# A change to a kernel

A Trainium2 kernel in raw Bass. Each change is traced through the code before it is run; then its result is given, and at the end why.

## The inputs

From the reference program:

~~~python
kernel_name = 'mk_decoder_preln_d1_seqx_r8_c416c8'
~~~

The reference program's inputs, by name, type and shape:

~~~text
x: float32 [64, 64, 128]
ctx_1024: float32 [64, 64, 128]
mask_BxSxS2_if1: int32 [64, 64, 64]
L0_attn_wq: float32 [128, 128]
L0_attn_bq: float32 [128]
L0_attn_wk: float32 [128, 128]
L0_attn_bk: float32 [128]
L0_attn_wv: float32 [128, 128]
L0_attn_bv: float32 [128]
L0_attn_wo: float32 [128, 128]
L0_attn_bo: float32 [128]
L0_xattn_qw: float32 [128, 128]
L0_xattn_qb: float32 [128]
L0_xattn_kw: float32 [128, 128]
L0_xattn_kb: float32 [128]
L0_xattn_vw: float32 [128, 128]
L0_xattn_vb: float32 [128]
L0_xattn_ow: float32 [128, 128]
L0_xattn_ob: float32 [128]
L0_ffn_centroids: float32 [8, 128]
L0_ffn_ln_g: float32 [8, 128]
L0_ffn_ln_b: float32 [8, 128]
L0_ffn_w1: float32 [8, 512, 128]
L0_ffn_b1: float32 [8, 512]
L0_ffn_w2: float32 [8, 128, 512]
L0_ffn_b2: float32 [8, 128]
~~~

## The kernel

This version passes the check below. Parts that the changes do not touch are left out, as marked.

~~~python
import concourse.bass as bass
from concourse import mybir
from contextlib import ExitStack
B, S, D, H = 64, 64, 128, 16
HD = D // H
E, F = 8, 512
P = 128
T = B * S
NT = T // P
CHUNK = 512
UNITS = CHUNK // P
SEQS = CHUNK // S
NCH = T // CHUNK
GROUPS = 4
GH = H // GROUPS
PAIRS = H // 2
STK = 96
FC = F // P
FT = 40
EPS = 1e-5
MASKED = -2.0 ** 40
SCALE = HD ** -0.5
WCOLS = F + F + FC + D
PH = 4
ITERS = NCH // 2
C_ID, C_TRI, C_COS, C_SIN = 0, 128, 256, 320
# ... lines 27 to 32 left out
def decoder_layer(nc, x, ctx_in, mask_q, mask_k, wts, bias_cols, bv_cols, bo_rows, consts, centro, ln_g, ln_b,
# ... lines 34 to 37 left out
    with es:
        def sb(name, shape, dt=f32):
            return es.enter_context(nc.sbuf_tensor(name, shape, dt))
        def sem(name):
            return es.enter_context(nc.semaphore(name))
# ... lines 43 to 45 left out
        ident = cst[:, C_ID:C_ID + P]
        tri = cst[:, C_TRI:C_TRI + P]
        negid = sb("negid", [P, P], bf16)
        idb = sb("idb", [P, P], bf16)
# ... lines 50 to 56 stand in the diff
        bvc = sb("bvc", [P, 2])
        bor = sb("bor", [1, 2, D])
        bo_eff = sb("bo_eff", [P, 2, D])
        cT = sb("cT", [P, E])
        lng = sb("lng", [P, E])
        lnb = sb("lnb", [P, E])
        w1raw = sb("w1raw", [P, E, F])
        wpack = sb("wpack", [P, E, WCOLS])
        b1raw = sb("b1raw", [P, E, FC])
# ... lines 66 to 69 left out
        stack_mem = sb("stack_mem", [P, 3 * GROUPS * CHUNK], f16)
        *qs, ks = [stack_mem[0:STK, i * GROUPS * CHUNK:(i + 1) * GROUPS * CHUNK].rearrange("p (g t) -> p g t", g=GROUPS)
                   for i in range(3)]
        kbd_mem = [sb(f"kbd{i}", [P, GROUPS * GH * CHUNK], f16) for i in range(2)]
        kbd = [m[0:STK, :].rearrange("p (g b s t) -> p g b s t", g=GROUPS, b=SEQS, s=GH) for m in kbd_mem]
        v9 = [sb(f"v9_{i}", [P, SEQS, PAIRS, 2, HD + 1]) for i in range(2)]
        mraw = [sb(f"mraw{i}", [P, 2, UNITS, S], i32) for i in range(2)]
        madd = [sb(f"madd{i}", [P, 2, UNITS, S], bf16) for i in range(2)]
# ... lines 78 to 84 stand in the diff
        cxT = sb("cxT", [P, SEQS, 2, S])
        t_sin = [sb(f"t_sin{i}", [P, CHUNK]) for i in range(2)]
# ... lines 87 to 89 left out
        mx = [sb(f"mx{i}", [P, H], bf16) for i in range(2)]
        prob = [sb(f"prob{i}", [P, PAIRS * S]) for i in range(4)]
# ... lines 92 to 98 stand in the diff
                size *= d
# ... lines 100 to 115 stand in the diff
        sel = late_sb(0, NT)
        oh = late_sb(1, E, NT)
        pre = late_sb(1, E, NT)
# ... lines 119 to 133 left out
        hT = [late_sb(i, FC, P) for i in range(2)]
        yt = [late_sb(0, D) for i in range(4)]
        bank = [es.enter_context(nc.psum_tensor(f"bank{i}", [P, 512], f32)) for i in range(8)]
# ... lines 137 to 143 stand in the diff
        bo_mm, bo_done = sem("bo_mm"), sem("bo_done")
        spare, ln_own, ln_stats, rstd_own, rstd_ok = sem("spare"), sem("ln_own"), sem("ln_stats"), sem("rstd_own"), sem("rstd_ok")
        xn_ok, xb_ok = sem("xn_ok"), sem("xb_ok")
        p_mm, p_read = sem("p_mm"), [sem("p_read0"), sem("p_read1")]
        rope_ok, hi_ok, lo_ok = sem("rope_ok"), sem("hi_ok"), sem("lo_ok")
        kbd_ok = sem("kbd_ok")
        a_mm, mx_ok, b_mm, exp_ok, pv_mm = sem("a_mm"), sem("mx_ok"), sem("b_mm"), sem("exp_ok"), sem("pv_mm")
        rden_ok, on_ok, ot_mm, ot_ok, wo_mm, res_ok = (sem("rden_ok"), sem("on_ok"), sem("ot_mm"), sem("ot_ok"),
# ... lines 152 to 158 stand in the diff
        zeroed, scattered, scaled = sem("zeroed"), sem("scattered"), sem("scaled")
        wb_in = [sem(f"wb_in{r}") for r in range(4)]
        xt_in = [sem(f"xt_in{r}") for r in range(4)]
        yt_out = [sem(f"yt_out{r}") for r in range(4)]
        xtT_mm, xtT_ok, h_mm, relu_act, relu_dve, y_mm, y_ok = (sem("xtT_mm"), sem("xtT_ok"), sem("h_mm"), sem("relu_act"),
# ... lines 164 to 176 stand in the diff
        CROSS_ITEMS = [n for step in STEPS_CROSS for part in step for n in part]
        def items(k):
            return SELF_ITEMS if k % PH < 2 else CROSS_ITEMS
# ... lines 180 to 185 stand in the diff
            return place(k, item) % 2
        def written(it, k, item):
            return it * BODY_USES + (place(k, item) + 1)
        def earlier_read(it, k, item):
            return it * (BODY_USES // 2) + place(k, item) // 2
        def read_out(it, k, item):
            return it * (BODY_USES // 2) + (place(k, item) // 2 + 1)
        block = es.enter_context(nc.Block())
        @block.sync
        def _(sp):
# ... lines 196 to 209 left out
            sp.dma_start(bvc[:, :], bv_cols).then_inc(w_in, 16)
            sp.dma_start(bor[:, :, :], bo_rows).then_inc(w_in, 16)
            load_x(1 * CHUNK, 1)
            load_ctx(0 * CHUNK, 2)
# ... lines 214 to 223 stand in the diff
                             w2t[e, :, :].rearrange("(c p) d -> p c d", p=P)).then_inc(ffw_in, 16)
                sp.dma_start(wpack[:, e, 2 * F + FC:WCOLS], b2[e:e + 1, :].to_broadcast([P, D])).then_inc(ffw_in, 16)
            with sp.Fori(0, ITERS - 1) as it:
                for k in range(2):
                    row = ((it + 1) * 2 + k) * CHUNK
                    sp.wait_ge(xn_ok, it * PH + (k + 3))
                    load_x(row, k)
                    sp.wait_ge(p_mm, written(it, k + 2, "C"))
# ... lines 232 to 241 stand in the diff
                col = sp.snap(expert * WCOLS)
                sp.dma_start(xt[r][:, :], xs_dram[bass.ds(row, P), :]).then_inc(xt_in[r], 16)
                sp.dma_start(wb[r][:, :], wflat[:, bass.ds(col, WCOLS)]).then_inc(wb_in[r], 16)
# ... lines 245 to 252 left out
            with sp.Fori(0, FT // FU - 1) as i:
                store_and_load(i, False)
            store_and_load(FT // FU - 1, True)
# ... lines 256 to 266 stand in the diff
                self_attn = k % PH < 2
                src = xnT if self_attn else cxT
                if name == "T":
                    pe.wait_ge(xn_ok, it * PH + (k + 1))
                    for u in range(UNITS):
                        last = nc.tensor.transpose(bk[:, u * P:(u + 1) * P], xn[:, u, :], ident)
# ... lines 273 to 283 left out
                elif name in ("V0", "V1"):
                    for j in range(4):
                        seq = 4 * int(name[1]) + j
                        last = nc.tensor.matmul(bk[:, j * D:(j + 1) * D], src[:, seq, :, :].rearrange("p a s -> p (a s)"),
                                                w[:, WV if self_attn else XV, :], start=True, stop=True)
                else:
                    if name == "K":
                        for n in ("T",) if self_attn else ("T", "C"):
                            pe.wait_ge(p_read[pbank(k, n)], read_out(it, k, n))
                    wi = {"Q": WQ, "Qr": WQR, "K": WK, "Kr": WKR}[name] if self_attn else {"Q": XQ, "K": XK}[name]
# ... lines 294 to 299 stand in the diff
                    pe.wait_ge(madd_ok, it * 2 + (k - 1))
# ... lines 301 to 352 left out
            def out_transpose(it, k, u):
                pe.wait_ge(on_ok, it * UB + (k * UNITS + u + 1 + START))
                pe.wait_ge(res_ok, it * UB + (k * UNITS + u + START))
                nc.tensor.transpose(bankY[:, 0:P], on[:, :, :].rearrange("p h d -> p (h d)"), ident).then_inc(ot_mm, 1)
            def out_project(it, k, u):
                pe.wait_ge(ot_ok, it * UB + (k * UNITS + u + 1))
# ... lines 359 to 367 stand in the diff
            for a in range(2):
                nc.tensor.matmul(bankY[:, a * P:(a + 1) * P], bvc[:, a:a + 1].broadcast_to([P, P]), w[:, WO if a == 0 else XO, :],
                                 start=True, stop=False)
                last = nc.tensor.matmul(bankY[:, a * P:(a + 1) * P], ones[0:1, :], bor[0:1, a, :], start=False, stop=True)
            last.then_inc(bo_mm, 1)
            for name in items(0):
# ... lines 374 to 422 stand in the diff
                             start=True, stop=True).then_inc(rank_mm, 1)
# ... lines 424 to 457 left out
        def _(act):
# ... lines 459 to 465 stand in the diff
            def copy_rows(it, k, name, dst):
                act.wait_ge(p_mm, written(it, k, name))
                nc.scalar.activation(dst[:, :, :, :], bankP[pbank(k, name)][:, :].rearrange("p (b s) -> p b s", b=SEQS)
                                     .unsqueeze(2).broadcast_to([P, SEQS, 2, S]), ACT.Copy).then_inc(p_read[pbank(k, name)], 1)
# ... lines 470 to 476 stand in the diff
                    bias = bcol[:, 5 - part:6 - part]
                    act.wait_ge(p_mm, written(it, k, name))
                    nc.scalar.activation(phi[part][:, :], bk[:, :], ACT.Identity, bias=bias).then_inc(hi_ok, 1)
                    act.wait_ge(lo_ok, it * (PH * 2) + (k * 2 - 1 + part))
                    nc.scalar.activation(p32[part][:, :], bk[:, :], ACT.Identity, bias=bias).then_inc(p_read[pbank(k, name)], 1)
            def values(it, k, name):
                bk, j = bankP[pbank(k, name)], int(name[1])
# ... lines 484 to 487 left out
                for t in range(2):
                    half = slice(t * S, (t + 1) * S)
                    ins = nc.scalar.activation(v9[k % 2][half, 4 * j:4 * j + 4, :, t, 0:HD], src[half, :, :, t, :], ACT.Copy)
                ins.then_inc(p_read[pbank(k, name)], 1)
            def stack(it, k, name):
                bk, g = bankP[pbank(k, name)], int(name[2])
# ... lines 494 to 499 stand in the diff
                nc.scalar.activation(prob[(2 * u + b) % 4][:, :], bankB[b][:, :], ACT.Exp, scale=SCALE).then_inc(exp_ok, 1)
            def copy_out_t(it, k, u):
                act.wait_ge(ot_mm, it * UB + (k * UNITS + u + 1 + START))
                nc.scalar.activation(onT[:, :], bankY[:, 0:P], ACT.Copy).then_inc(ot_ok, 1)
            def prepare(it, k, names):
                for name in names:
                    if name == "T":
                        copy_rows(it, k, name, xnT)
                    elif name == "C":
                        copy_rows(it, k, name, cxT)
                    elif name in ("K", "Q"):
# ... lines 511 to 548 stand in the diff
                for j in range(FU):
                    act.wait_ge(xtT_mm, i * FU + (j + 1))
                    act.wait_ge(h_mm, i * FU + (max(j - 1, 0) + START))
# ... lines 552 to 559 left out
        def _(dve):
# ... lines 561 to 579 left out
            for part, blocks in enumerate((((0, 2), (1,)), ((0, 1), (2,)))):
                for hl in range(2):
                    for blk in blocks[hl]:
                        ins = nc.vector.tensor_copy(sel16[:, part, hl, :, 32 * blk:32 * blk + 32],
                                                    ident.rearrange("p (g r) -> p g r", g=GROUPS))
            ins.then_inc(setup_dve, 1)
            def rows(k, u):
                return (xin if k % PH < 2 else x1)[k % 2][:, u, :]
# ... lines 588 to 594 stand in the diff
                if u == UNITS - 1:
# ... lines 596 to 602 stand in the diff
            def norm(it, k):
                if k > 0:
                    dve.wait_ge(p_mm, written(it, k - 1, "T"))
                dve.wait_ge(rstd_ok, it * PH + (k + 1))
                for u in range(UNITS):
                    ins = nc.vector.tensor_scalar(xn[:, u, :], rows(k, u), mv[:, u, 0:1], rstd[:, u:u + 1], ALU.subtract, ALU.mult)
                ins.then_inc(xn_ok, 1)
# ... lines 610 to 621 left out
            def mask_terms(it, k):
                dve.wait_ge(m_in[k % 2], it * 32 + 32)
                dve.wait_ge(b_mm, it * 2 * UB + ((k - 1) * 2 * UNITS + START))
                nc.vector.tensor_scalar(madd[k % 2][:, :, :, :], mraw[k % 2][:, :, :, :], 0.0, MASKED, ALU.is_equal, ALU.mult)\
                    .then_inc(madd_ok, 1)
            def mask_keys(it, k):
                for name in ("SK2", "SK3"):
                    dve.wait_ge(p_read[pbank(k, name)], read_out(it, k, name))
                if k > 0:
                    dve.wait_ge(b_mm, it * 2 * UB + ((k - 1) * 2 * UNITS + START))
                for s in range(GH):
                    nc.vector.tensor_scalar(kbd[k % 2][:, :, :, s, :], ks[:, :, :].rearrange("p g (b t) -> p g b t", b=SEQS), cst[0:STK, C_MASK + s:C_MASK + s + 1],
                                            None, ALU.mult).then_inc(kbd_ok, 1)
            def maxima(it, k, u):
                if k > 0 or u > 0:
                    dve.wait_ge(b_mm, it * 2 * UB + (2 * (k * UNITS + u) - 2 + START))
                for h in range(2):
                    dve.wait_ge(a_mm, it * 2 * UB + (2 * (k * UNITS + u) + h + 1))
                    nc.vector.tensor_reduce(mx[u % 2][:, 8 * h:8 * h + 8], bankA[h][:, :].rearrange("p (h t) -> p h t", t=S),
                                            AX.X, ALU.max).then_inc(mx_ok, 1)
            def normalise(it, k, u):
                dve.wait_ge(pv_mm, it * 2 * UB + (2 * (k * UNITS + u) + 2 + PV0))
                o9 = bankO[:, 0:H * 9].rearrange("p (h d) -> p h d", h=H)
                nc.vector.reciprocal(rden[:, :], o9[:, :, HD]).then_inc(rden_ok, 1)
                dve.wait_ge(rden_ok, it * UB + (k * UNITS + u + 1))
                dve.wait_ge(ot_mm, it * UB + (k * UNITS + u + START))
                nc.vector.tensor_tensor(on[:, :, :], o9[:, :, 0:HD], rden[:, :].unsqueeze(2).broadcast_to([P, H, HD]),
                                        ALU.mult).then_inc(on_ok, 1)
            def residual(it, k, u):
                dve.wait_ge(wo_mm, it * UB + (k * UNITS + u + 1))
                if u == 0:
                    dve.wait_ge(xb_ok, it * PH + (k + 1))
                if k % PH < 2:
                    dst = x1[k % 2][:, u, :]
                else:
                    dst = x2[:, bass.ds(it * (2 * UNITS) + ((k % 2) * UNITS + u), 1), :].rearrange("p a d -> p (a d)")
                nc.vector.tensor_tensor(dst, bankY[:, P:2 * P], xb[k % 2][:, u, :], ALU.add).then_inc(res_ok, 1)
            for u in range(UNITS):
                row_stats(0, 0, u)
            moments(0, 0)
            norm(0, 0)
            for name in ("K", "Kr", "Q", "Qr"):
# ... lines 664 to 736 stand in the diff
            chained(nc.vector.tensor_tensor(eq[:, :, :], eq[:, :, :], cst[:, C_RANK:C_RANK + E].unsqueeze(1).broadcast_to([P, NT, E]),
                                            ALU.mult))
            chained(nc.vector.tensor_reduce(sel[:, :], eq[:, :, :], AX.X, ALU.max))
# ... lines 740 to 759 left out
            chained(nc.vector.tensor_tensor(geq[:, :, :], cst[:, C_IOTA:C_IOTA + FT].unsqueeze(2).broadcast_to([P, FT, E]),
                                            tinc[:, :].unsqueeze(1).broadcast_to([P, FT, E]), ALU.is_ge))
# ... lines 762 to 767 stand in the diff
            dve.sem_inc(relu_dve, Y0)
            dve.sem_inc(y_ok, Y0)
            def hidden(i, j):
                dve.wait_ge(h_mm, i * FU + (j + 1 + START))
                dve.wait_ge(y_mm, i * FU + (j - 1 + Y0))
                for c in range(2, FC):
                    ins = nc.vector.tensor_scalar(hT[j % 2][:, c, :], bankP[j % 2][:, (c - 2) * P:(c - 1) * P],
# ... lines 775 to 781 left out
            with dve.Fori(0, FT // FU) as i:
                for j in range(FU):
                    hidden(i, j)
# ... lines 785 to 794 stand in the diff
            UB = PH * UNITS
            pool.sem_inc(base_ok, START)
            nc.gpsimd.memset(minus_half[:, :], -0.5)
# ... lines 798 to 817 left out
            def low(it, k, part):
                name = "KQ"[part]
                if k % PH < 2:
                    pool.wait_ge(p_read[pbank(k, name + "r")], read_out(it, k, name + "r"))
                    if k > 0:
                        pool.wait_ge(lo_ok, it * (PH * 2) + (k * 2 - 1 + part))
                    nc.gpsimd.tensor_tensor(p32[part][:, :], p32[part][:, :], t_sin[part][:, :], ALU.add).then_inc(rope_ok, 1)
                    pool.wait_ge(hi_ok, it * (PH * 2) + (k * 2 + part + 1))
                else:
                    pool.wait_ge(p_read[pbank(k, name)], read_out(it, k, name))
                nc.gpsimd.tensor_tensor(plo[part][:, :], p32[part][:, :], phi[part][:, :], ALU.subtract).then_inc(lo_ok, 1)
            pool.wait_ge(bo_done, 1)
# ... lines 830 to 867 stand in the diff
                    .then_inc(scattered, 16)
# ... lines 869 to 883 left out
    bq, bk = a["L0_attn_bq"], a["L0_attn_bk"]
# ... lines 885 to 917 left out
~~~

## The check

Each version is built for the chip and then run in the instruction-level simulator with its race detector on. The run must end, and the outputs must be finite and agree with the reference within bounds. A version can fail by a data race, a semaphore race, a deadlock, NaN or inf, wrong values, a read of memory that it has not written, or a refusal by the build. The simulator fills memory that was never written with NaN and refuses most reads of bytes that still belong to an earlier tile. The race detector takes semaphore waits and drains, with what follows from them, as order. Queue order serves between TensorE's matmuls and transposes, except in the row-tile case below; on another engine it does not order a compute instruction's write after an earlier compute instruction's read, whatever the distance. It also counts as data races, when nothing orders them, two engines on one PSUM bank and 32-partition quadrant, reads included; two matmuls from different row tiles of one tiling mode into one bank and quadrant; and two Pool instructions in which different Q7 cores both read or both write the same 16 partitions, the cores being counted from each operand's start partition. A wait on an engine's compute instruction covers its earlier compute instructions. Most reads of SBUF or PSUM bytes last written under another tensor's name are refused, padding included.

## Change 1, to the kernel above

~~~diff
--- before.py
+++ after.py
@@ -50,7 +50,7 @@
         dupid = [sb(f"dupid{b}", [P, 2, S], bf16) for b in range(2)]
         sel16 = sb("sel16", [P, 2, 2, GROUPS, STK], f16)
         ones = sb("ones", [P, P])
-        minus_half = sb("minus_half", [P, NT])
+        minus_half = sb("minus_half", [P, UNITS])
         eps_col = sb("eps_col", [P, UNITS])
         w = sb("w", [P, 10, P])
         bcol = sb("bcol", [P, 6])
@@ -78,7 +78,7 @@
         stats = sb("stats", [P, UNITS, 6])
         mv = sb("mv", [P, UNITS, 2])
         ve = sb("ve", [P, UNITS])
-        scratch = sb("scratch", [P, 1])
+        scratch = sb("scratch", [P, 3])
         rstd = sb("rstd", [P, UNITS])
         xn = sb("xn", [P, UNITS, D])
         xnT = sb("xnT", [P, SEQS, 2, S])
@@ -92,7 +92,8 @@
         rden = sb("rden", [P, H])
         on = sb("on", [P, H, HD])
         onT = sb("onT", [P, P])
-        late = [stack_mem[:, :].bitcast(f32), kbd_mem[1][:, 2 * WCOLS:].bitcast(f32)]
+        late = [stack_mem[:, :].bitcast(f32), kbd_mem[1][:, 2 * WCOLS:].bitcast(f32),
+                w1raw[:, :, :].rearrange("p e f -> p (e f)")]
         def late_sb(i, *dims):
             size = 1
             for d in dims:
@@ -100,16 +101,15 @@
             got, late[i] = late[i][:, 0:size], late[i][:, size:]
             return got if len(dims) == 1 else got.rearrange("p (a b) -> p a b", a=dims[0])
         x2 = sb("x2", [P, NT, D])
-        base = w1raw[:, :, :].rearrange("p e f -> p (e f)").rearrange("p (t d) -> p t d", d=D)
         xhat = sb("xhat", [P, NT, D])
-        stat3 = late_sb(0, NT, 6)
-        mv3 = sb("mv3", [P, NT, 2])
-        r1 = sb("r1", [P, NT])
-        r2 = sb("r2", [P, NT])
-        rtmp = sb("rtmp", [P, NT])
-        xl = [late_sb(0, D) for i in range(4)]
-        xlT = [late_sb(0, P) for i in range(4)]
-        aff = late_sb(1, NT, E)
+        stat3 = sb("stat3", [P, UNITS, 6])
+        mv3 = sb("mv3", [P, UNITS, 2])
+        r1 = sb("r1", [P, UNITS])
+        r2 = sb("r2", [P, UNITS])
+        rtmp = sb("rtmp", [P, UNITS])
+        xl = late_sb(2, UNITS, D)
+        xlT = late_sb(2, UNITS, P)
+        aff = late_sb(2, NT, E)
         amax = late_sb(0, NT)
         alpha = late_sb(0, NT)
         eq = late_sb(1, NT, E)
@@ -137,7 +137,7 @@
         bankA, bankB, bankO, bankY, bankP = bank[0:2], bank[2:4], bank[4], bank[5], bank[6:8]
         w_in, x_in, c_in = sem("w_in"), [sem("x_in0"), sem("x_in1")], [sem("c_in0"), sem("c_in1")]
         m_in, madd_ok = [sem("m_in0"), sem("m_in1")], sem("madd_ok")
-        ffw_in = sem("ffw_in")
+        ffw_in, w1_in = sem("ffw_in"), sem("w1_in")
         sel_zero = sem("sel_zero")
         setup_dve, setup_pool = sem("setup_dve"), sem("setup_pool")
         v9_zero, v9_ok = sem("v9_zero"), sem("v9_ok")
@@ -152,7 +152,7 @@
                                                        sem("wo_mm"), sem("res_ok"))
         b1_mm, b1_ok = sem("b1_mm"), sem("b1_ok")
         mv3_own, mv3_ok, r_own, r_ok = sem("mv3_own"), sem("mv3_ok"), sem("r_own"), sem("r_ok")
-        xl_ok, xlT_mm, xlT_ok, aff_mm, aff_ok = sem("xl_ok"), sem("xlT_mm"), sem("xlT_ok"), sem("aff_mm"), sem("aff_ok")
+        xl_ok = sem("xl_ok")
         xhat_ok, base_ok = sem("xhat_ok"), sem("base_ok")
         route, amax_ok, sig_ok, oh_ok, rank_mm, rank_ok, et_ok = (sem("route"), sem("amax_ok"), sem("sig_ok"), sem("oh_ok"),
                                                                   sem("rank_mm"), sem("rank_ok"), sem("et_ok"))
@@ -164,13 +164,14 @@
                                                                 sem("relu_dve"), sem("y_mm"), sem("y_ok"))
         yg_in = [sem(f"yg_in{c}") for c in range(NT // 4)]
         out_ok, out_done = sem("out_ok"), sem("out_done")
+        B1_COL = H * (HD + 1)
         FU = 8
         wflat = wpack[:, :, :].rearrange("p e c -> p (e c)")
         START = 1
         EXP0, PV0 = 2, 4
-        XLT0, AFF0, AFM0, XT0, RELU0, Y0 = 2, 2, 4, 2, 2, 4
-        STEPS_SELF = [[[], []], [["T"], ["K", "Kr"]], [["Q", "Qr"], ["SK0", "SK1", "SK2", "SK3"]],
-                      [["SQ0", "SQ1", "SQ2", "SQ3"], ["V0", "V1"]]]
+        XT0, RELU0, Y0 = 2, 2, 4
+        STEPS_SELF = [[[], []], [["T"], ["K", "Kr"]], [["Q", "Qr"], ["L", "SK0", "SK1", "SK2", "SK3"]],
+                      [["A", "SQ0", "SQ1", "SQ2", "SQ3"], ["V0", "V1"]]]
         STEPS_CROSS = [[[], []], [["T", "C"], ["K"]], [["Q"], ["SK0", "SK1", "SK2", "SK3"]],
                        [["SQ0", "SQ1", "SQ2", "SQ3"], ["V0", "V1"]]]
         SELF_ITEMS = [n for step in STEPS_SELF for part in step for n in part]
@@ -180,6 +181,12 @@
         def step_items(k, u, after):
             return (STEPS_SELF if k % PH < 2 else STEPS_CROSS)[u][after]
         BODY_USES = 2 * len(SELF_ITEMS) + 2 * len(CROSS_ITEMS)
+        def finish_place(it, k, name):
+            if isinstance(it, int) and it == ITERS - 1:
+                return PH, {"L": "T", "A": "K"}[name] if k < PH else {"L": "Kr", "A": "Q"}[name]
+            return k + 1, name
+        def finished(it, k):
+            return it * 2 + (k - 2)
         def place(k, item):
             return sum(len(items(j)) for j in range(k)) + items(k).index(item)
         def pbank(k, item):
@@ -214,10 +221,10 @@
             load_ctx(1 * CHUNK, 3)
             load_masks(0 * CHUNK, 2)
             load_masks(1 * CHUNK, 3)
-            sp.dma_start(cT[:, :], centro).then_inc(ffw_in, 16)
-            sp.dma_start(lng[:, :], ln_g).then_inc(ffw_in, 16)
-            sp.dma_start(lnb[:, :], ln_b).then_inc(ffw_in, 16)
-            sp.dma_start(w1raw[:, :, :], w1t.rearrange("e d f -> d e f")).then_inc(ffw_in, 16)
+            sp.dma_start(cT[:, :], centro).then_inc(w1_in, 16)
+            sp.dma_start(lng[:, :], ln_g).then_inc(w1_in, 16)
+            sp.dma_start(lnb[:, :], ln_b).then_inc(w1_in, 16)
+            sp.dma_start(w1raw[:, :, :], w1t.rearrange("e d f -> d e f")).then_inc(w1_in, 16)
             sp.dma_start(b1raw[:, :, :], b1c).then_inc(ffw_in, 16)
             for e in range(E):
                 sp.dma_start(wpack[:, e, F:2 * F].rearrange("p (c d) -> p c d", c=FC),
@@ -232,10 +239,11 @@
                     load_ctx(row, k + 2)
                     sp.wait_ge(madd_ok, it * 2 + (k + 1))
                     load_masks(row, k + 2)
-            sp.wait_ge(ffw_in, 16 * (5 + 2 * E))
+            sp.wait_ge(ffw_in, 16 * (1 + 2 * E))
             sp.wait_ge(scaled, 1)
             sp.wait_ge(scattered, 16 * NT)
             sp.wait_ge(et_ok, 1)
+            sp.wait_ge(b1_ok, 1)
             def load_tile(tile, r):
                 row = sp.snap(tile * P)
                 expert = sp.value_load(et[0:1, bass.ds(tile, 1)], min_val=0, max_val=E - 1)
@@ -256,11 +264,19 @@
             for c in range(NT // 4):
                 sp.wait_ge(out_ok, 4 * c + 4)
                 sp.dma_start(out[c * CHUNK:(c + 1) * CHUNK, :].rearrange("(u p) d -> p u d", p=P),
-                             base[:, 4 * c:4 * c + 4, :]).then_inc(out_done, 16)
+                             x2[:, 4 * c:4 * c + 4, :]).then_inc(out_done, 16)
             sp.wait_ge(out_done, 16 * (NT // 4))
         @block.tensor
         def _(pe):
             def item(it, k, name):
+                if name in "LA":
+                    if k > PH - 1:
+                        (transpose_rows if name == "L" else affinity)(it, k - 1)
+                    else:
+                        pe.wait_ge(p_read[pbank(k, name)], earlier_read(it, k, name))
+                        pe.sem_inc(p_read[pbank(k, name)], 1)
+                        pe.sem_inc(p_mm, 1)
+                    return
                 par, bk = k % 2, bankP[pbank(k, name)]
                 if place(k, name) > 1 or k > 0:
                     pe.wait_ge(p_read[pbank(k, name)], earlier_read(it, k, name))
@@ -294,6 +310,23 @@
                     last = nc.tensor.matmul(bk[:, :].rearrange("p (b s) -> p b s", b=SEQS), w[:, wi, :], (xnT if name[0] == "Q" else src)[:, :, 0, :], start=True, stop=True)
                 last.then_inc(p_mm, 1)
             UB = PH * UNITS
+            def bank_for(it, k, name):
+                kk, nm = finish_place(it, k, name)
+                pe.wait_ge(p_read[pbank(kk, nm)], earlier_read(it, kk, nm))
+                return bankP[pbank(kk, nm)]
+            def transpose_rows(it, k):
+                bk = bank_for(it, k, "L")
+                pe.wait_ge(xl_ok, finished(it, k))
+                for u in range(UNITS):
+                    last = nc.tensor.transpose(bk[:, u * P:(u + 1) * P], xl[:, u, :], ident)
+                last.then_inc(p_mm, 1)
+            def affinity(it, k):
+                bk = bank_for(it, k, "A")
+                kl, nl = finish_place(it, k, "L")
+                pe.wait_ge(p_read[pbank(kl, nl)], read_out(it, kl, nl))
+                for u in range(UNITS):
+                    last = nc.tensor.matmul(bk[:, u * E:(u + 1) * E], xlT[:, u, :], cT[:, :], start=True, stop=True)
+                last.then_inc(p_mm, 1)
             def scores(it, k, u):
                 par = k % 2
                 if u == 0 and k % PH > 1:
@@ -359,9 +392,8 @@
                 nc.tensor.matmul(bankY[:, P:2 * P], onT[:, :], w[:, WO if k % PH < 2 else XO, :],
                                  start=True, stop=True).then_inc(wo_mm, 1)
             pe.sem_inc(pv_mm, PV0)
-            for s in (ot_mm, b_mm, xlT_mm, h_mm):
+            for s in (ot_mm, b_mm, h_mm):
                 pe.sem_inc(s, START)
-            pe.sem_inc(aff_mm, AFM0)
             pe.sem_inc(y_mm, Y0)
             pe.wait_ge(w_in, 80)
             pe.wait_ge(setup_dve, 8)
@@ -374,49 +406,42 @@
                 item(0, 0, name)
             scores(0, 0, 0)
             pe.wait_ge(bo_done, 1)
-            def body(it, last):
-                for k in range(PH):
-                    for u in range(UNITS):
-                        first, final = k == 0 and u == 0, k == PH - 1 and u == UNITS - 1
-                        pk, pu = (k, u - 1) if u else (k - 1, UNITS - 1)
-                        scores_t(it, k, u, 0)
-                        if not first:
-                            out_transpose(it, pk, pu)
-                        scores_t(it, k, u, 1)
-                        if not first:
-                            out_project(it, pk, pu)
-                        ahead = not (last and k == PH - 1)
-                        for name in step_items(k + 1, u, 0) if ahead else ():
-                            item(it, k + 1, name)
-                        if not (last and final):
-                            scores(it, k + (u + 1) // UNITS, (u + 1) % UNITS)
-                        attend(it, k, u)
-                        for name in step_items(k + 1, u, 1) if ahead else ():
-                            item(it, k + 1, name)
-                out_transpose(it, PH - 1, UNITS - 1)
-                out_project(it, PH - 1, UNITS - 1)
-            with pe.Fori(0, ITERS - 1) as it:
-                body(it, False)
-            body(ITERS - 1, True)
-            pe.wait_ge(ffw_in, 16 * (5 + 2 * E))
-            pe.wait_ge(res_ok, NT * 2 + START)
+            pe.wait_ge(w1_in, 64)
             for e in range(E):
                 for c in range(FC):
-                    last = nc.tensor.matmul(bankY[:, e * FC + c:e * FC + c + 1], w1raw[:, e, c * P:(c + 1) * P], lnb[:, e:e + 1],
-                                            start=True, stop=True)
+                    last = nc.tensor.matmul(bankO[:, B1_COL + e * FC + c:B1_COL + e * FC + c + 1],
+                                            w1raw[:, e, c * P:(c + 1) * P], lnb[:, e:e + 1], start=True, stop=True)
             last.then_inc(b1_mm, 1)
-            def affinity(i, j):
-                pe.wait_ge(xlT_ok, i * 4 + (j + 1 + XLT0))
-                pe.wait_ge(aff_ok, i * 4 + (j - 1 + AFF0))
-                nc.tensor.matmul(bankB[j % 2][:, 0:E], xlT[j][:, :], cT[:, :], start=True, stop=True).then_inc(aff_mm, 1)
-            with pe.Fori(0, NT // 4) as i:
-                for j in range(4):
-                    pe.wait_ge(xl_ok, i * 4 + (j + 1))
-                    pe.wait_ge(xlT_ok, i * 4 + (j - 1 + XLT0))
-                    nc.tensor.transpose(bankA[j % 2][:, 0:P], xl[j][:, :], ident).then_inc(xlT_mm, 1)
-                    if j > 0:
-                        affinity(i, j - 1)
-                affinity(i, 3)
+            def phase(it, k, last=False):
+                for u in range(UNITS):
+                    ahead = not last
+                    scores_t(it, k, u, 0)
+                    if k or u:
+                        out_transpose(it, *((k, u - 1) if u else (k - 1, UNITS - 1)))
+                    scores_t(it, k, u, 1)
+                    if k or u:
+                        out_project(it, *((k, u - 1) if u else (k - 1, UNITS - 1)))
+                    if last and u == 3:
+                        affinity(it, k)
+                    for name in step_items(k + 1, u, 0) if ahead else ():
+                        item(it, k + 1, name)
+                    if ahead or u < UNITS - 1:
+                        scores(it, k + (u + 1) // UNITS, (u + 1) % UNITS)
+                    attend(it, k, u)
+                    if last and u == 2:
+                        transpose_rows(it, k)
+                    for name in step_items(k + 1, u, 1) if ahead else ():
+                        item(it, k + 1, name)
+            phase(0, 0)
+            with pe.Fori(0, ITERS - 1) as it:
+                for k in range(1, PH + 1):
+                    phase(it, k)
+            for k in range(1, PH):
+                phase(ITERS - 1, k, k == PH - 1)
+            out_transpose(ITERS - 1, PH - 1, UNITS - 1)
+            out_project(ITERS - 1, PH - 1, UNITS - 1)
+            transpose_rows(ITERS - 1, PH)
+            affinity(ITERS - 1, PH)
             pe.wait_ge(oh_ok, 1)
             nc.tensor.matmul(bankP[0][:, 0:E * NT], tri, oh[:, :, :].rearrange("p e t -> p (e t)"), start=True, stop=True)
             nc.tensor.matmul(bankP[1][:, 0:E * NT], ones[:, :], oh[:, :, :].rearrange("p e t -> p (e t)"),
@@ -459,7 +484,6 @@
             UB = PH * UNITS
             act.sem_inc(xhat_ok, START)
             act.sem_inc(exp_ok, EXP0)
-            act.sem_inc(xlT_ok, XLT0)
             act.sem_inc(xtT_ok, XT0)
             act.sem_inc(relu_act, RELU0)
             act.wait_ge(w_in, 80)
@@ -470,7 +494,7 @@
             def high(it, k, part):
                 name = "KQ"[part]
                 if k % PH < 2:
-                    act.wait_ge(rope_ok, it * 4 + (2 * (k if k < PH else 2) + part + 1))
+                    act.wait_ge(rope_ok, it * 4 + (2 * (k if k < 2 else k - 2) + part + 1))
                     nc.scalar.activation(phi[part][:, :], p32[part][:, :], ACT.Copy).then_inc(hi_ok, 1)
                 else:
                     bk = bankP[pbank(k, name)]
@@ -494,6 +518,11 @@
                 act.wait_ge(p_mm, written(it, k, name))
                 nc.scalar.activation((ks if name[1] == "K" else qs[k % 2])[:, g, :], bk[0:STK, :], ACT.Copy)\
                     .then_inc(p_read[pbank(k, name)], 1)
+            def copy_rows_t(it, k):
+                kk, nm = finish_place(it, k, "L")
+                act.wait_ge(p_mm, written(it, kk, nm))
+                nc.scalar.activation(xlT[:, :, :].rearrange("p a d -> p (a d)"), bankP[pbank(kk, nm)][:, :], ACT.Copy)\
+                    .then_inc(p_read[pbank(kk, nm)], 1)
             def exps(it, k, u, b):
                 act.wait_ge(b_mm, it * 2 * UB + (2 * (k * UNITS + u) + b + 1 + START))
                 act.wait_ge(pv_mm, it * 2 * UB + (2 * (k * UNITS + u) + b - 3 + PV0))
@@ -511,38 +540,44 @@
                         high(it, k, 0 if name == "K" else 1)
                     elif name[0] == "S":
                         stack(it, k, name)
+                    elif name == "L" and k > PH - 1:
+                        copy_rows_t(it, k - 1)
                     elif name in ("V0", "V1"):
                         values(it, k, name)
             act.wait_ge(bo_mm, 1)
             nc.scalar.activation(bo_eff[:, :, :].rearrange("p a d -> p (a d)"), bankY[:, 0:2 * P], ACT.Copy).then_inc(bo_done, 1)
             act.wait_ge(v9_ok, 1)
             prepare(0, 0, items(0))
-            def body(it, last):
-                for k in range(PH):
-                    for u in range(UNITS):
-                        first = k == 0 and u == 0
-                        ahead = not (last and k == PH - 1)
-                        exps(it, k, u, 0)
-                        if ahead and u == 2:
-                            prepare(it, k + 1, ["K"])
-                        if not first:
-                            copy_out_t(it, *((k, u - 1) if u else (k - 1, UNITS - 1)))
-                        exps(it, k, u, 1)
-                        if ahead:
-                            prepare(it, k + 1, [n for after in range(2) for n in step_items(k + 1, u, after) if n != "K"])
-                copy_out_t(it, PH - 1, UNITS - 1)
+            def expert_rows(it, k):
+                for u in range(UNITS):
+                    ins = nc.scalar.activation(
+                        xhat[:, bass.ds(it * (2 * UNITS) + ((k - 3) * UNITS + u), 1), :].rearrange("p a d -> p (a d)"),
+                        xl[:, u, :], ACT.Copy, scale=r2[:, u:u + 1])
+                ins.then_inc(xhat_ok, 1)
+            def phase(it, k, last=False):
+                for u in range(UNITS):
+                    ahead = not last
+                    exps(it, k, u, 0)
+                    if ahead and u == 2:
+                        prepare(it, k + 1, ["K"])
+                    if k or u:
+                        copy_out_t(it, *((k, u - 1) if u else (k - 1, UNITS - 1)))
+                    exps(it, k, u, 1)
+                    if last and u == 2:
+                        copy_rows_t(it, k)
+                    if ahead:
+                        prepare(it, k + 1, [n for after in range(2) for n in step_items(k + 1, u, after) if n != "K"])
+                    if k > 2 and u == 3:
+                        expert_rows(it, k)
+            phase(0, 0)
             with act.Fori(0, ITERS - 1) as it:
-                body(it, False)
-            body(ITERS - 1, True)
-            act.wait_ge(r_ok, 1)
-            with act.Fori(0, NT // 4) as i:
-                for j in range(4):
-                    act.wait_ge(xlT_mm, i * 4 + (j + 1 + START))
-                    act.wait_ge(aff_mm, i * 4 + (j - 3 + AFM0))
-                    nc.scalar.activation(xlT[j][:, :], bankA[j % 2][:, 0:P], ACT.Copy).then_inc(xlT_ok, 1)
-                    act.wait_ge(xl_ok, i * 4 + (j + 1))
-                    nc.scalar.activation(xhat[:, bass.ds(i * 4 + j, 1), :].rearrange("p a d -> p (a d)"), xl[j][:, :], ACT.Copy,
-                                         scale=r2[:, bass.ds(i * 4 + j, 1)]).then_inc(xhat_ok, 1)
+                for k in range(1, PH + 1):
+                    phase(it, k)
+            for k in range(1, PH):
+                phase(ITERS - 1, k, k == PH - 1)
+            copy_out_t(ITERS - 1, PH - 1, UNITS - 1)
+            copy_rows_t(ITERS - 1, PH)
+            expert_rows(ITERS - 1, PH)
             act.wait_ge(amax_ok, 1)
             nc.scalar.activation(alpha[:, :], amax[:, :], ACT.Exp, scale=-1.0).then_inc(sig_ok, 1)
             with act.Fori(0, FT // FU) as i:
@@ -588,7 +623,7 @@
             def row_stats(it, k, u):
                 if k % PH < 2:
                     if u == 0:
-                        dve.wait_ge(x_in[k % 2], it * 16 + (16 if k < PH else 32))
+                        dve.wait_ge(x_in[k % 2], it * 16 + (k // PH + 1) * 16)
                 else:
                     dve.wait_ge(res_ok, it * UB + ((k - 2) * UNITS + u + 1 + START))
                 ins = nc.vector.bn_stats(stats[:, u, :], rows(k, u))
@@ -596,7 +631,7 @@
                     ins.then_inc(ln_own, 1)
             def moments(it, k):
                 dve.wait_ge(ln_own, it * PH + (k + 1))
-                nc.vector.memset(scratch[:, :], 0.0).then_inc(spare, 1)
+                nc.vector.memset(scratch[:, 0:1], 0.0).then_inc(spare, 1)
                 for u in range(UNITS):
                     ins = nc.vector.bn_aggr(mv[:, u, :], stats[:, u, :])
                 ins.then_inc(ln_stats, 1)
@@ -664,73 +699,92 @@
                 rotate(0, 0, name)
             mask_keys(0, 0)
             maxima(0, 0, 0)
-            def body(it, last):
-                for k in range(PH):
-                    for u in range(UNITS):
-                        ahead = not (last and k == PH - 1)
-                        if k or u:
-                            pk, pu = (k, u - 1) if u else (k - 1, UNITS - 1)
-                            residual(it, pk, pu)
-                            if pk % PH < 2:
-                                row_stats(it, pk + 2, pu)
-                        if ahead:
-                            if u == 0:
-                                if (k + 1) % PH < 2:
-                                    for v in range(UNITS):
-                                        row_stats(it, k + 1, v)
-                                moments(it, k + 1)
-                            if u == 1 and (k + 1) % PH > 1:
-                                mask_terms(it, k + 1)
-                            if u == 2 and (k + 1) % PH < 2:
-                                rotate(it, k + 1, "Q")
-                                rotate(it, k + 1, "Qr")
-                            if u == UNITS - 1:
-                                mask_keys(it, k + 1)
-                        if not (last and k == PH - 1 and u == UNITS - 1):
-                            maxima(it, k + (u + 1) // UNITS, (u + 1) % UNITS)
-                        normalise(it, k, u)
-                        if ahead:
-                            if u == 0:
-                                norm(it, k + 1)
-                            if u == 1 and (k + 1) % PH < 2:
-                                rotate(it, k + 1, "K")
-                                rotate(it, k + 1, "Kr")
-                residual(it, PH - 1, UNITS - 1)
+            def out_stats(it, k, u):
+                dve.wait_ge(res_ok, it * UB + (k * UNITS + u + 1 + START))
+                nc.vector.memset(scratch[:, 1:2], 0.0).then_inc(spare, 1)
+                ins = nc.vector.bn_stats(stat3[:, u, :], x2[:, bass.ds(it * (2 * UNITS) + ((k % 2) * UNITS + u), 1), :]
+                                         .rearrange("p a d -> p (a d)"))
+                if u == UNITS - 1:
+                    ins.then_inc(mv3_own, 1)
+            def out_moments(it, k):
+                dve.wait_ge(mv3_own, finished(it, k))
+                nc.vector.memset(scratch[:, 2:3], 0.0).then_inc(spare, 1)
+                for u in range(UNITS):
+                    ins = nc.vector.bn_aggr(mv3[:, u, :], stat3[:, u, :])
+                ins.then_inc(mv3_ok, 1)
+            def third_norm(it, k):
+                dve.wait_ge(b1_mm, 1)
+                dve.wait_ge(scaled, 1)
+                dve.wait_ge(xhat_ok, finished(it, k) - 1 + START)
+                dve.wait_ge(base_ok, finished(it, k) - 1 + START)
+                dve.wait_ge(r_ok, finished(it, k))
+                for u in range(UNITS):
+                    ins = nc.vector.tensor_scalar(xl[:, u, :], x2[:, bass.ds(it * (2 * UNITS) + ((k - 3) * UNITS + u), 1), :]
+                                                  .rearrange("p a d -> p (a d)"), mv3[:, u, 0:1], r1[:, u:u + 1],
+                                                  ALU.subtract, ALU.mult)
+                ins.then_inc(xl_ok, 1)
+            def copy_affinity(it, k):
+                kk, nm = finish_place(it, k, "A")
+                dve.wait_ge(p_mm, written(it, kk, nm))
+                nc.vector.tensor_copy(aff[:, bass.ds(it * (2 * UNITS) + (k - 3) * UNITS, UNITS), :],
+                                      bankP[pbank(kk, nm)][:, 0:UNITS * E].rearrange("p (u e) -> p u e", e=E))\
+                    .then_inc(p_read[pbank(kk, nm)], 1)
+            def finish_unit(it, pk, pu):
+                residual(it, pk, pu)
+                if pk % PH < 2:
+                    row_stats(it, pk + 2, pu)
+                else:
+                    out_stats(it, pk, pu)
+            def phase(it, k, last=False):
+                for u in range(UNITS):
+                    ahead = not last
+                    if k or u:
+                        finish_unit(it, *((k, u - 1) if u else (k - 1, UNITS - 1)))
+                    if k > 2 and u == 3:
+                        copy_affinity(it, k)
+                    if ahead:
+                        if u == 0:
+                            if (k + 1) % PH < 2:
+                                for v in range(UNITS):
+                                    row_stats(it, k + 1, v)
+                            moments(it, k + 1)
+                        if u == 1 and (k + 1) % PH > 1:
+                            mask_terms(it, k + 1)
+                        if u == 2 and (k + 1) % PH < 2:
+                            rotate(it, k + 1, "Q")
+                            rotate(it, k + 1, "Qr")
+                        if u == UNITS - 1:
+                            mask_keys(it, k + 1)
+                    if k > 2 and u == 0:
+                        out_moments(it, k)
+                    if ahead or u < UNITS - 1:
+                        maxima(it, k + (u + 1) // UNITS, (u + 1) % UNITS)
+                    if k > 2 and u == 2:
+                        third_norm(it, k)
+                    normalise(it, k, u)
+                    if ahead:
+                        if u == 0:
+                            norm(it, k + 1)
+                        if u == 1 and (k + 1) % PH < 2:
+                            rotate(it, k + 1, "K")
+                            rotate(it, k + 1, "Kr")
+            phase(0, 0)
             with dve.Fori(0, ITERS - 1) as it:
-                body(it, False)
-            body(ITERS - 1, True)
-            dve.wait_ge(res_ok, 2 * NT + START)
-            for t in range(NT):
-                ins = nc.vector.bn_stats(stat3[:, t, :], x2[:, t, :])
-            ins.then_inc(mv3_own, 1)
-            dve.wait_ge(mv3_own, 1)
-            for t in range(NT):
-                ins = nc.vector.bn_aggr(mv3[:, t, :], stat3[:, t, :])
-            ins.then_inc(mv3_ok, 1)
-            dve.wait_ge(b1_mm, 1)
-            nc.vector.tensor_tensor(wpack[:, :, 2 * F:2 * F + FC], bankY[:, 0:E * FC].rearrange("p (e c) -> p e c", e=E),
-                                    b1raw[:, :, :], ALU.add).then_inc(b1_ok, 1)
-            dve.sem_inc(aff_ok, AFF0)
-            dve.wait_ge(r_ok, 1)
-            with dve.Fori(0, NT // 4) as i:
-                for j in range(4):
-                    one = bass.ds(i * 4 + j, 1)
-                    dve.wait_ge(xlT_mm, i * 4 + START)
-                    dve.wait_ge(xhat_ok, i * 4 + START)
-                    dve.wait_ge(base_ok, i * 4 + START)
-                    nc.vector.tensor_scalar(xl[j][:, :], x2[:, one, :].rearrange("p a d -> p (a d)"),
-                                            mv3[:, one, 0:1].rearrange("p a d -> p (a d)"), r1[:, one],
-                                            ALU.subtract, ALU.mult).then_inc(xl_ok, 1)
-                for j in range(4):
-                    dve.wait_ge(aff_mm, i * 4 + (j + 1 + AFM0))
-                    nc.vector.tensor_copy(aff[:, bass.ds(i * 4 + j, 1), :].rearrange("p a d -> p (a d)"),
-                                          bankB[j % 2][:, 0:E]).then_inc(aff_ok, 1)
+                for k in range(1, PH + 1):
+                    phase(it, k)
+            for k in range(1, PH):
+                phase(ITERS - 1, k, k == PH - 1)
+            finish_unit(ITERS - 1, PH - 1, UNITS - 1)
+            out_moments(ITERS - 1, PH)
+            third_norm(ITERS - 1, PH)
+            copy_affinity(ITERS - 1, PH)
             step = [0]
             def chained(ins):
                 step[0] += 1
                 ins.then_inc(route, 1)
                 dve.wait_ge(route, step[0])
-            dve.wait_ge(aff_ok, NT + AFF0)
+            kk, nm = finish_place(ITERS - 1, PH, "A")
+            dve.wait_ge(p_read[pbank(kk, nm)], read_out(ITERS - 1, kk, nm))
             nc.vector.tensor_reduce(amax[:, :], aff[:, :, :], AX.X, ALU.max).then_inc(amax_ok, 1)
             dve.wait_ge(amax_ok, 1)
             chained(nc.vector.tensor_tensor(eq[:, :, :], aff[:, :, :], amax[:, :].unsqueeze(2).broadcast_to([P, NT, E]), ALU.is_ge))
@@ -762,6 +816,8 @@
             chained(nc.vector.tensor_reduce(etf[:, :], geq[:, :, :], AX.X, ALU.add))
             chained(nc.vector.tensor_scalar(etf[:, :], etf[:, :], float(E - 1), None, ALU.min))
             nc.vector.tensor_copy(et[:, :], etf[:, :]).then_inc(et_ok, 1)
+            nc.vector.tensor_tensor(wpack[:, :, 2 * F:2 * F + FC], bankO[:, B1_COL:B1_COL + E * FC].rearrange("p (e c) -> p e c", e=E),
+                                    b1raw[:, :, :], ALU.add).then_inc(b1_ok, 1)
             dve.wait_ge(sig_ok, 1)
             chained(nc.vector.tensor_scalar(amax[:, :], alpha[:, :], 1.0, None, ALU.add))
             chained(nc.vector.reciprocal(alpha[:, :], amax[:, :]))
@@ -785,10 +841,9 @@
                     if j > 0:
                         result(i, j - 1)
                 result(i, FU - 1)
-            dve.wait_ge(base_ok, NT + START)
             for t in range(NT):
                 dve.wait_ge(yg_in[t // 4], 64)
-                nc.vector.scalar_tensor_tensor(base[:, t, :], xhat[:, t, :], alpha[:, t:t + 1], base[:, t, :],
+                nc.vector.scalar_tensor_tensor(x2[:, t, :], xhat[:, t, :], alpha[:, t:t + 1], x2[:, t, :],
                                                ALU.mult, ALU.add).then_inc(out_ok, 1)
         @block.gpsimd
         def _(pool):
@@ -830,38 +885,48 @@
             prepare_rows(0, 0)
             low(0, 0, 0)
             low(0, 0, 1)
-            pool.wait_ge(ffw_in, 16 * (5 + 2 * E))
+            pool.wait_ge(w1_in, 64)
             for e in range(E):
                 last = nc.gpsimd.tensor_tensor(wpack[:, e, 0:F], w1raw[:, e, :], lng[:, e:e + 1].broadcast_to([P, F]), ALU.mult)
             last.then_inc(scaled, 1)
-            def body(it, last):
-                for k in range(1, PH if last else PH + 1):
-                    prepare_rows(it, k)
-                    low(it, k, 0)
-                    low(it, k, 1)
+            def deviations(it, k):
+                count = [(k - 3) * 5]
+                def chained(ins):
+                    count[0] += 1
+                    ins.then_inc(r_own, 1)
+                    pool.wait_ge(r_own, it * 10 + count[0])
+                pool.wait_ge(mv3_ok, finished(it, k))
+                chained(nc.gpsimd.tensor_tensor(rtmp[:, :], mv3[:, :, 1], eps_col[:, :], ALU.add))
+                chained(nc.gpsimd.tensor_tensor(r1[:, :], rtmp[:, :], minus_half[:, :], ALU.pow))
+                chained(nc.gpsimd.tensor_tensor(rtmp[:, :], r1[:, :], r1[:, :], ALU.mult))
+                chained(nc.gpsimd.tensor_tensor(rtmp[:, :], rtmp[:, :], mv3[:, :, 1], ALU.mult))
+                chained(nc.gpsimd.tensor_tensor(rtmp[:, :], rtmp[:, :], eps_col[:, :], ALU.add))
+                pool.wait_ge(xhat_ok, finished(it, k) - 1 + START)
+                nc.gpsimd.tensor_tensor(r2[:, :], rtmp[:, :], minus_half[:, :], ALU.pow).then_inc(r_ok, 1)
+            def add_rows(it, k):
+                pool.wait_ge(xl_ok, finished(it, k))
+                part = x2[:, bass.ds(it * (2 * UNITS) + (k - 3) * UNITS, UNITS), :]
+                nc.gpsimd.tensor_tensor(part, part, xl[:, :, :], ALU.add).then_inc(base_ok, 1)
+            def phase(it, k, last=False):
+                if not last:
+                    prepare_rows(it, k + 1)
+                if k > 2:
+                    deviations(it, k)
+                if not last:
+                    low(it, k + 1, 0)
+                    low(it, k + 1, 1)
+                if k > 2:
+                    add_rows(it, k)
+            phase(0, 0)
+            pool.wait_ge(zeroed, 16 * (FT // 8))
             with pool.Fori(0, ITERS - 1) as it:
-                body(it, False)
-            body(ITERS - 1, True)
-            n = [0]
-            def chained(ins):
-                n[0] += 1
-                ins.then_inc(r_own, 1)
-                pool.wait_ge(r_own, n[0])
-            pool.wait_ge(mv3_ok, 1)
-            chained(nc.gpsimd.tensor_scalar(rtmp[:, :], mv3[:, :, 1], EPS, None, ALU.add))
-            chained(nc.gpsimd.tensor_tensor(r1[:, :], rtmp[:, :], minus_half[:, :], ALU.pow))
-            chained(nc.gpsimd.tensor_tensor(rtmp[:, :], r1[:, :], r1[:, :], ALU.mult))
-            chained(nc.gpsimd.tensor_tensor(rtmp[:, :], rtmp[:, :], mv3[:, :, 1], ALU.mult))
-            chained(nc.gpsimd.tensor_scalar(rtmp[:, :], rtmp[:, :], EPS, None, ALU.add))
-            pool.wait_ge(zeroed, 16 * (FT // 8))
-            nc.gpsimd.tensor_tensor(r2[:, :], rtmp[:, :], minus_half[:, :], ALU.pow).then_inc(r_ok, 1)
-            with pool.Fori(0, NT // 4) as i:
-                for j in range(4):
-                    one = bass.ds(i * 4 + j, 1)
-                    pool.wait_ge(xl_ok, i * 4 + (j + 1))
-                    nc.gpsimd.tensor_tensor(base[:, one, :].rearrange("p a d -> p (a d)"), xl[j][:, :],
-                                            x2[:, one, :].rearrange("p a d -> p (a d)"), ALU.add).then_inc(base_ok, 1)
-            pool.wait_ge(xhat_ok, NT + START)
+                for k in range(1, PH + 1):
+                    phase(it, k)
+            for k in range(1, PH):
+                phase(ITERS - 1, k, k == PH - 1)
+            deviations(ITERS - 1, PH)
+            add_rows(ITERS - 1, PH)
+            pool.wait_ge(xhat_ok, NCH + START)
             pool.wait_ge(rank_ok, 1)
             for t in range(NT):
                 pool.indirect_dma_start(xs_dram, bass.IndirectOffsetOnAxis(ap=pos[:, t:t + 1], axis=0), xhat[:, t, :], None)\
~~~

### Trace

1. Hunks in order.
- `minus_half` shrinks to `[P, UNITS]` and `scratch` grows to 3 columns.
- `late` gains `w1raw` as region 2. `base` disappears. `stat3`, `mv3`, `r1`, `r2`, `rtmp` become per-chunk. `xl`, `xlT`, `aff` move into `w1raw`.
- New semaphore `w1_in` is split from `ffw_in`. `xlT_*`, `aff_*` go.
- `B1_COL` = 16*9 = 144. Items "L" and "A" join `STEPS_SELF`. `finish_place` and `finished` are new.
- sync: cT, lng, lnb, w1raw now raise `w1_in`. `b1raw` and the wpack loads stay on `ffw_in`. `wait_ge(b1_ok, 1)` is added and the output comes from `x2`.
- PE: dummy "L"/"A" items, `transpose_rows`, `affinity`, b1 matmuls into `bankO` before phase 0, loops rotated to k = 1..4.
- ACT: `copy_rows_t`, `expert_rows`. DVE: `out_stats`, `out_moments`, `third_norm`, `copy_affinity`, a moved b1 add, no final `base_ok` wait.
- Pool: `w1_in` wait, `deviations`, in-place `add_rows`, rotated loop.

2. Place counts. A self phase now has 1+2+2+1+4+1+4+2 = 17 items, a cross phase 14, so `BODY_USES` = 62 and half is 31. Parity survives an iteration. `(it,5,"L")` sits at it*62+62+17+5, the same place as `(it+1,1,"L")`. In the tail, `finish_place` maps k=3 to T (place 62) and K (63), and k=4 to Kr (64) and Q (65). These are contiguous after 61, so the counts agree.

3. Loop rotation. `phase(0,0)` prepares k=1, the loop runs it=0..2 with k=1..4, and the tail runs k=1..3 at it=3. `high` uses `k-2` for k=4,5, giving rope counts 2*2 and 2*3 plus part+1, which continue the series. `row_stats` at k=5 waits 32 + it*16, and k//PH+1 = 2 matches. The final `out_transpose(3,3,3)` is present.

4. Third norm chain, it=0, k=3. `finished` = 1. DVE u=0 raises `mv3_ok` to 1. Pool `deviations` counts `r_own` 1..5, then `r_ok` 1. DVE u=2 `third_norm` waits `r_ok` 1, `xhat_ok` 1 and `base_ok` 1, the last two met by START. k=4 uses `r_own` 6..10. At it=3, k=4 `finished` = 8. Could Pool block itself? `add_rows(3)` follows `low(4, ...)`, whose Q inputs DVE produces at u=2 before `third_norm`. No cycle appears.

5. Reuse of `xl`. `third_norm` waits the previous `xhat_ok`, and ACT had already waited `p_mm` for the transposes in `copy_rows_t`; Pool's reading is covered by `base_ok`. `xlT` is rewritten only after the next transposes' `p_mm`, behind the earlier affinity matmuls; the Trainium skill says matmuls complete in program order. Region 2 overwrites `w1raw` after `dve.wait_ge(b1_mm, 1)` and `dve.wait_ge(scaled, 1)`, its two readers.

6. b1 in `bankO`: columns 144..175, beyond attention's 0..143. A start flag in the bank clears bits, not data, by the Trainium skill's PSUM page, so the sums survive. DVE reads them after the last `copy_affinity`, behind all attention matmuls. Expert tiles start only after sync's `wait_ge(b1_ok, 1)`.

7. Dummy items. For k=0 "L" is place 5: PE waits `p_read[1]` >= 2 (K and Q read), then does `pe.sem_inc(p_mm, 1)`. Qr, place 4, was issued just before and lies on bank 0. Nothing shows its matmul complete. The PSUM page warns that a sequencer increment can pass a matmul in flight, so DVE's wait for `p_mm` >= 5 on Qr could be met by the dummy. Whether `sem_inc` here is held behind the matmul is not shown by the printed lines. This remains a possible semaphore race.

8. Operands of the moved b1 add: `nc.vector.tensor_tensor(wpack[..., 2*F:2*F+FC], bankO[...], b1raw[:, :, :], ALU.add)`. One PSUM input, one SBUF input, both legal. Who orders the load of `b1raw`? Its DMA is `sp.dma_start(b1raw[:, :, :], b1c).then_inc(ffw_in, 16)`.

9. Before the change PE waited `ffw_in` 16*(5+2E) = 336 before the b1 matmuls, and DVE inherited it through `b1_mm`. Pool waited for it as well. Both now wait `w1_in` 64, which counts only cT, lng, lnb and w1raw. The remaining wait, `sp.wait_ge(ffw_in, 16 * (1 + 2 * E))` = 272, is on sync. Sync then waits `et_ok` and `b1_ok`, raised by DVE itself, and sends DVE nothing between.

10. Could `w1_in` cover `b1raw`, since both come from the sync queue? No: `b1raw` is issued after w1raw, and the DMA page states that completion is not FIFO per issuing engine. Could later `x_in` completions cover it? Those are other semaphores; whether they cover it is left open here. ACT and Pool hold no `ffw_in` wait in the changed lines. So the DMA write of `b1raw` and DVE's read are likely unordered, though in time the load probably landed long before. The left-out DVE lines 740-759 are not shown; no DVE wait on `ffw_in` is printed.

11. The removed `dve.wait_ge(base_ok, NT + START)`. The last `add_rows` raises `base_ok` to 9, while the last `third_norm` waits only 8. The final DVE step writes `x2` after `yg_in`, a DMA count. Pool issues the scatters after `add_rows`, but issue is not completion; Pool's tail is partly left out. This is a second weak place over `x2[:, 28:32, :]`.

12. Weighing. The loop algebra and values hold. The `b1raw` read against its load likely exists on every schedule for a detector that follows waits. The dummy `p_mm` increment may be met earlier, but rests on how `sem_inc` is ordered on PE. The `x2` tail adds to the data-race side. The forecast is a data race, most firmly on `b1raw`.

Verdict before the run: it fails with a data race (chance of passing: 14 in 100).

### Result

The version failed with a semaphore race.

~~~text
SemaphoreRace: PE (I-642) increments semaphore 124:p_mm from 5 to 6 and is not ordered after DVE (I-5365)'s wait for it >= 5, which can be met by PE (I-639) (incremented it to 5) and also by this update: on hardware the wait may pass after either.
~~~

## Trying a fix

Step 7 found it: I-639 is `Qr`'s last matmul, raising `p_mm` to 5; I-642 is dummy `L`'s `pe.sem_inc(p_mm, 1)`; I-5365 is DVE's wait for `Qr`. Dummies must await earlier increments. Steps 9 and 11 took `b1raw` and `x2` as unordered, so both get waits.

~~~diff
--- before.py
+++ after.py
@@ -276,4 +276,5 @@
                         pe.wait_ge(p_read[pbank(k, name)], earlier_read(it, k, name))
                         pe.sem_inc(p_read[pbank(k, name)], 1)
+                        pe.wait_ge(p_mm, written(it, k, name) - 1)
                         pe.sem_inc(p_mm, 1)
                     return
@@ -817,4 +818,5 @@
             chained(nc.vector.tensor_scalar(etf[:, :], etf[:, :], float(E - 1), None, ALU.min))
             nc.vector.tensor_copy(et[:, :], etf[:, :]).then_inc(et_ok, 1)
+            dve.wait_ge(ffw_in, 16 * (1 + 2 * E))
             nc.vector.tensor_tensor(wpack[:, :, 2 * F:2 * F + FC], bankO[:, B1_COL:B1_COL + E * FC].rearrange("p (e c) -> p e c", e=E),
                                     b1raw[:, :, :], ALU.add).then_inc(b1_ok, 1)
@@ -842,4 +844,5 @@
                         result(i, j - 1)
                 result(i, FU - 1)
+            dve.wait_ge(base_ok, NCH + START)
             for t in range(NT):
                 dve.wait_ge(yg_in[t // 4], 64)
~~~

For `L` at `k` = 0 PE now waits for `p_mm` 5, so the increment to 6 follows every increment that DVE counted; `A` waits for 10 in the same way, and `k` = 1 continues the series. The totals 272 on `ffw_in` and 9 on `base_ok` are both reached, with no producer waiting on the new waits, so no deadlock is expected. A fault in left-out lines that the first message hid is the main risk. Chance of passing: 76 in 100.

The patched version passed the check.

The run confirms the three waits together; the patched version was not run on a chip. The `p_mm` wait cures the reported race by adding order on PE. It gives up PE's freedom to pass a dummy while the preceding matmul is in flight. The words "must await earlier increments" are stricter than the rule: a dummy increment ordered after DVE's wait itself would be safe as well. The `ffw_in` hunk was not tested alone. "Unordered" for `x2` rests partly on left-out lines of Pool's tail, so it is only likely.

## Why change 1 failed

The Trainium skill's PSUM page decides the case: the sequencer waits only for dispatch of earlier engine instructions, so its increment marks no matmul's completion. Before the change the printed item code raised `p_mm` only from matmuls, which complete in program order.

A chip could be harmed too: DVE could read the bank before or during the write, giving stale data or a PSUM collision (not run).

The trace in hindsight. Step 7 found the exact pair, with the right counts, then left it as a "possible semaphore race" because the hold on `sem_inc` "is not shown by the printed lines". The PSUM page it cited already decides that, and the printed dummy branch has no wait on `p_mm`.

Step 12 then ranked `b1raw` above it and said that race "exists on every schedule". That was too strong: steps 8 to 10 rightly saw that no printed DVE wait names `ffw_in`, but DVE also waits for the `x_in` counts of `load_x` DMAs issued after `b1raw` on the sync queue, on the same 16 engines, and by the DMA page each engine's increment lands only after its earlier writes. The patched version adds the wait, and the one run shown without it names only the semaphore race.

Step 11's missing `base_ok` wait is closed in the patched version too. No run shows it failing alone.

To carry over. When a placeholder increment from the sequencer is inserted into a semaphore that matmuls also raise, check it against every wait that does not count it: it must be ordered after that wait, or after the increments that the wait counts. A wait on the same engine for the count of the preceding matmul gives the second. Here the dummy's wait on the reads of the other bank gave neither.
